# A change to a kernel

A Trainium2 kernel in raw Bass. Each change is traced through the code before it is run; then its result is given, and at the end why.

## The inputs

From the reference program:

~~~python
kernel_name = 'mk_conv_preact_d2_conv_nhwc16_8150a6'
_drawn_inputs = setup_inputs
def setup_inputs(seed: int = 0):
    np.random.seed(seed)
    _w = jnp.asarray
    def _rec_inputs():
        import jax
        import jax.numpy as jnp
        _gk = jax.random.key(seed)
        x = -7.109e-05 + 0.9999 * jax.random.normal(jax.random.fold_in(_gk, 1), (64, 256, 256, 16), jnp.float32)
        return x
    x = _rec_inputs()
    def _L0_conv_setup():
        import jax, jax.numpy as jnp
        import numpy as np
        from jax import lax
        N, H, W, C = (64, 256, 256, 16)
        O, K = (16, 3)
        key = jax.random.key(seed)
        k_in, k_u, k_v, k_w = jax.random.split(key, 4)
        u = jax.random.normal(k_u, (O, K), dtype=jnp.float32) * np.sqrt(2.0 / (O + K)).astype(np.float32)
        v = jax.random.normal(k_v, (O, K), dtype=jnp.float32) * np.sqrt(2.0 / (O + K)).astype(np.float32)
        w = jax.random.normal(k_w, (O, C), dtype=jnp.float32) * np.sqrt(2.0 / (O + C)).astype(np.float32)
        b = jnp.zeros((O,), dtype=jnp.float32)
        inputs = jax.random.normal(k_in, (N, H, W, C), dtype=jnp.float32)
        return {'inputs': inputs, 'u': u, 'v': v, 'w': w, 'b': b}
    _L0_conv_all = _L0_conv_setup()
    _L0_conv_in = {k: v for k, v in _L0_conv_all.items() if k in ('u', 'v', 'w', 'b', )}
    del _L0_conv_all
    def _L1_conv_setup():
        import jax, jax.numpy as jnp
        import numpy as np
        from jax import lax
        N, H, W, C = (64, 256, 256, 16)
        O, K = (16, 3)
        key = jax.random.key(seed)
        k_in, k_u, k_v, k_w = jax.random.split(key, 4)
        u = jax.random.normal(k_u, (O, K), dtype=jnp.float32) * np.sqrt(2.0 / (O + K)).astype(np.float32)
        v = jax.random.normal(k_v, (O, K), dtype=jnp.float32) * np.sqrt(2.0 / (O + K)).astype(np.float32)
        w = jax.random.normal(k_w, (O, C), dtype=jnp.float32) * np.sqrt(2.0 / (O + C)).astype(np.float32)
        b = jnp.zeros((O,), dtype=jnp.float32)
        inputs = jax.random.normal(k_in, (N, H, W, C), dtype=jnp.float32)
        return {'inputs': inputs, 'u': u, 'v': v, 'w': w, 'b': b}
    _L1_conv_all = _L1_conv_setup()
    _L1_conv_in = {k: v for k, v in _L1_conv_all.items() if k in ('u', 'v', 'w', 'b', )}
    del _L1_conv_all
    return {
        "x": x,
        "L0_conv_u": _L0_conv_in["u"],
        "L0_conv_v": _L0_conv_in["v"],
        "L0_conv_w": _L0_conv_in["w"],
        "L0_conv_b": _L0_conv_in["b"],
        "L1_conv_u": _L1_conv_in["u"],
        "L1_conv_v": _L1_conv_in["v"],
        "L1_conv_w": _L1_conv_in["w"],
        "L1_conv_b": _L1_conv_in["b"],
    }
def setup_inputs(seed=0):
    import zlib
    import numpy as np
    out = dict(_drawn_inputs(seed))
    spreads = {'L0_conv_b': (0.0, 0.1), 'L1_conv_b': (0.0, 0.1)}
    factors = {}
    for name, (base, spread) in spreads.items():
        noise = np.random.default_rng([zlib.crc32(name.encode()), seed]).standard_normal(out[name].shape)
        drawn = base * np.exp(spread * noise) if base else spread * noise
        out[name] = jnp.asarray(drawn.astype(out[name].dtype))
    for name, factor in factors.items():
        out[name] = (out[name] * factor).astype(out[name].dtype)
    return out
~~~

## The kernel

This version passes the check below. Lines that stand in the diff are not repeated here, as marked.

~~~python
from contextlib import ExitStack
import numpy as np
import concourse.bass as bass
from concourse import mybir
IMAGES, H, W, C = 64, 256, 256, 16
P = 128
Q = 32
QUADS = 4
EPS = 1e-5
GN_GROUPS = 8
TAPS = 3
# ... lines 12 to 61 stand in the diff
    ACT = mybir.ActivationFunctionType
    AX = mybir.AxisListType
    x_quads = x.rearrange("n (j h) (r w) c -> n r h j (w c)", h=Q, r=QUADS)
    out_quads = out.rearrange("n (j h) (r w) c -> n r h j (w c)", h=Q, r=QUADS)
    with ExitStack() as ctx:
        def sb(name, shape):
            return ctx.enter_context(nc.sbuf_tensor(name, shape, fp32))
        def sem(name):
            return ctx.enter_context(nc.semaphore(name))
# ... lines 71 to 81 stand in the diff
        w0 = sb("scaled0", [P, (2 * NTAP + 2) * Q])
        w1 = [sb(f"scaled1{i}", [P, (NTAP + 1) * Q]) for i in range(2)]
# ... lines 84 to 90 stand in the diff
        small = [sb(f"small{y}", [P, 4]) for y in range(2)]
# ... lines 92 to 98 stand in the diff
        keep = cst[:, CST - 2:CST - 1]
        drop = cst[:, CST - 1:CST]
        const_in = sem("const_in")
        zeros_set = sem("zeros_set")
        build_step = sem("build_step")
        image_in = sem("image_in")
        image_out = sem("image_out")
# ... lines 106 to 113 stand in the diff
        rooted = sem("rooted")
        scaled0 = sem("scaled0")
# ... lines 116 to 132 stand in the diff
            for y in range(2):
                sp.dma_start(par[y][:], params[y]).then_inc(const_in, 16)
            sp.dma_start(cst[:], consts).then_inc(const_in, 16)
            def load(p):
                if p:
                    sp.wait_ge(turned_in, SLOTS * p)
                for r in range(QUADS):
                    sp.dma_start(raw[Q * r:Q * (r + 1), :, :], x_quads[p, r]).then_inc(image_in, 16)
            def halo_of_evens(p):
                sp.wait_ge(turned_in, SLOTS * (p + 1))
                last = QUADS * SLOTS
# ... lines 144 to 150 stand in the diff
                sp.dma_start(t[P - Q:P, 0:QUADS - 1, SLOTS, inner], t[0:Q, 1:QUADS, 0, inner]).then_inc(halo1, 16)
                sp.dma_start(t[P - Q:P, QUADS - 1, SLOTS, inner], t[0:Q, 0, 0, inner]).then_inc(halo1, 16)
            load(0)
            halo_of_evens(0)
            load(1)
            for p in range(IMAGES):
                halo_of_odds(p)
                if p + 1 < IMAGES:
                    halo_of_evens(p + 1)
                if p + 2 < IMAGES:
                    load(p + 2)
        @block.gpsimd
        def _(pool):
            nc.gpsimd.memset(zeros[:], 0.0).then_inc(zeros_set, 1)
            def chunk(d):
                return N0[:, d::SLOTS, 1:1 + H]
            for p in range(IMAGES):
                for d in range(2, SLOTS + 1):
                    pool.wait_ge(turned_in, SLOTS * p + d)
                    if d == 2:
                        if p:
                            pool.wait_ge(reduced0, p)
                    else:
                        pool.wait_ge(folded, FOLDS * p + d - 2)
                    nc.gpsimd.tensor_tensor(fold[:], chunk(1) if d == 2 else fold[:], chunk(d),
# ... lines 176 to 319 stand in the diff
                                     ACT.Identity, bias=center[0]).then_inc(padded0, 1)
            def pad_odds(p):
                act.wait_ge(scaled1, p + 1)
                act.wait_ge(halo1, 16 * HALO1_DMAS * (p + 1))
                t = T1[p % 2]
                nc.scalar.activation(t[:, :, :, 0:HP:H + 1],
                                     zeros[:].rearrange("p (r k a) -> p r k a", a=2, r=QUADS),
                                     ACT.Identity, bias=center[1])
                for part, r, k in ((slice(0, Q), 0, 0), (slice(P - Q, P), QUADS - 1, SLOTS)):
                    ins = nc.scalar.activation(t[part, r, k, 1:1 + H], t[part, r, k, 1:1 + H], ACT.Identity,
# ... lines 330 to 336 stand in the diff
            act.wait_ge(zeros_set, 1)
            for d in range(1, SLOTS + 1):
                stats_of_evens(0, d)
            root(0, 0)
# ... lines 341 to 375 stand in the diff
        def _(dve):
            built = [0]
            def make(instruction):
                built[0] += 1
                instruction.then_inc(build_step, 1)
                dve.wait_ge(build_step, built[0])
            def weights(y):
                wt = par[y][:, 0:Q]
                u = par[y][:, Q:Q * (1 + SIDES)].rearrange("p (s m) -> p s m", s=SIDES)
                v = par[y][:, Q * (1 + SIDES):Q * (1 + SIDES + TAPS)].rearrange("p (i m) -> p i m", i=TAPS)
                taps = w_plain[y][:, 0:NTAP * Q].rearrange("p (t m) -> p t m", m=Q)
                whole = w_plain[y][:, NTAP * Q:(NTAP + 1) * Q]
                make(nc.vector.tensor_tensor(mixed[:], u, wt.unsqueeze(1).to_broadcast([P, SIDES, Q]), ALU.mult))
                for s in range(SIDES):
                    make(nc.vector.tensor_tensor(taps[:, s * TAPS:(s + 1) * TAPS, :], v,
                                                 mixed[:, s, :].unsqueeze(1).to_broadcast([P, TAPS, Q]), ALU.mult))
                make(nc.vector.tensor_reduce(whole, taps.rearrange("p t m -> p m t"), AX.X, ALU.add))
                if y == 0:
                    pad = w_plain[y][:, (NTAP + 1) * Q:(NTAP + 2) * Q]
                    ends = w_plain[y][:, (NTAP + 2) * Q:].rearrange("p (t m) -> p t m", m=Q)
                    for s in range(SIDES):
                        make(nc.vector.tensor_tensor(
                            ends[:, s * TAPS:(s + 1) * TAPS, :], taps[:, s * TAPS:(s + 1) * TAPS, :],
                            keep_side[:, s, :].unsqueeze(1).to_broadcast([P, TAPS, Q]), ALU.mult))
                    make(nc.vector.tensor_reduce(pad, ends.rearrange("p t m -> p m t"), AX.X, ALU.add))
                    make(nc.vector.tensor_tensor(pad, whole, pad, ALU.subtract))
# ... lines 402 to 428 stand in the diff
                instruction.then_inc(norm_step, 1)
                dve.wait_ge(norm_step, steps[0])
# ... lines 431 to 449 stand in the diff
                nc.vector.reciprocal(small[y][:, 0:1], small[y][:, 3:4]).then_inc(inverted, 1)
            def scale_weights(y, p):
                dve.wait_ge(rooted, norms_before(y, p) + 1)
                one = scale[:, y:y + 1]
                step(nc.vector.tensor_scalar(small[y][:, 2:3], small[y][:, 1:2], small[y][:, 1:2],
                                             small[y][:, 3:4], ALU.mult, ALU.mult))
                step(nc.vector.tensor_scalar(small[y][:, 2:3], small[y][:, 2:3], -0.5, 1.5, ALU.mult, ALU.add))
                step(nc.vector.tensor_tensor(one, small[y][:, 2:3], small[y][:, 1:2], ALU.mult))
                if y:
                    nc.vector.tensor_tensor(edge[:], center[1], drop, ALU.mult)
# ... lines 460 to 475 stand in the diff
            for d in range(1, SLOTS + 1):
                turn_in(0, d)
# ... lines 478 to 518 stand in the diff
    a_out, c_out = col[None, :] // C, col[None, :] % C
    perm = np.stack([(c_in == c_out) & (a_in == 1 - s) & (a_out == s) for s in range(SIDES)], 1)
    keep_side = np.stack([np.broadcast_to(a_out == s, (P, Q)) for s in range(SIDES)], 1)
    per = C // GN_GROUPS
    group = (c_in // per == c_out // per) / COUNT
    quad, a = part // Q, part % Q // C
    drop = ((quad == 0) & (a == 0)) | ((quad == QUADS - 1) & (a == 1))
    return np.concatenate([perm.reshape(P, -1), keep_side.reshape(P, -1), group, ~drop[:, None], drop[:, None]],
                          axis=1).astype(np.float32)
def layer_params(u, v, w, b):
    part, col = np.arange(P), np.arange(Q)
    a_in, c_in = part[:, None] % Q // C, part[:, None] % C
    a_out, l = np.broadcast_to(col[None, :] // C, (P, Q)), np.broadcast_to(col[None, :] % C, (P, Q))
    sides = []
    for s in range(SIDES):
        j = a_in - a_out + 2 * s
        sides.append(np.where((j >= 0) & (j < TAPS), u[l, np.clip(j, 0, TAPS - 1)], 0))
    rows = [v[l, i] for i in range(TAPS)]
    return np.concatenate([w[l, c_in], *sides, *rows, b[part % C][:, None]], axis=1).astype(np.float32)
def kernel(x, L0_conv_u, L0_conv_v, L0_conv_w, L0_conv_b, L1_conv_u, L1_conv_v, L1_conv_w, L1_conv_b):
    import concourse.bacc as bacc
    from concourse.bass_utils import run_bass_kernel_spmd
    layers = [[np.asarray(a) for a in q] for q in (
        (L0_conv_u, L0_conv_v, L0_conv_w, L0_conv_b), (L1_conv_u, L1_conv_v, L1_conv_w, L1_conv_b))]
    arrays = {"x": np.ascontiguousarray(x),
              "params": np.ascontiguousarray(np.stack([layer_params(*q) for q in layers])),
              "consts": np.ascontiguousarray(constants())}
    nc = bacc.Bacc("TRN2", target_bir_lowering=False, num_devices=1, dynamic_dma_scratch_size=1024)
    aps = {n: nc.dram_tensor("in_" + n, a.shape, mybir.dt.from_np(a.dtype), kind="ExternalInput").ap()
           for n, a in arrays.items()}
    out = nc.dram_tensor("out", (IMAGES, H, W, C), mybir.dt.float32, kind="ExternalOutput").ap()
    build(nc, aps["x"], aps["params"], aps["consts"], out)
    result = run_bass_kernel_spmd(nc, [{"in_" + n: a for n, a in arrays.items()}], core_ids=[0])
    return result.results[0]["out"]
~~~

## The check

Each version is built for the chip and then run in the instruction-level simulator with its race detector on. The run must end, and the outputs must be finite and agree with the reference within bounds. A version can fail by a data race, a semaphore race, a deadlock, NaN or inf, wrong values, a read of memory that it has not written, or a refusal by the build. The simulator fills memory that was never written with NaN and refuses most reads of bytes that still belong to an earlier tile.

## Change 1, to the kernel above

~~~diff
--- before.py
+++ after.py
@@ -12,50 +12,49 @@
 SIDES = 2
 SLOTS = 8
 HP = H + 2
-ROUNDS = SLOTS
+EACH = 2
+ROUNDS = SLOTS // EACH
 HB = H // Q
 RUN = W // QUADS * C
 BANK = 512
-SETS = 2
-T2_SLOTS = 3
 R_SLOTS = 2
 COUNT = H * W * 2
 NTAP = SIDES * TAPS
+FOLDS = SLOTS - 1
 PRM = Q * (1 + SIDES + TAPS) + 1
 CST = Q * (SIDES + SIDES + 1) + 2
 IN_DMAS, OUT_DMAS, HALO0_DMAS, HALO1_DMAS = QUADS, QUADS, 2, 3
-FOLDS = SLOTS - 1
-EVENS_IN_A = {5: (1,), 6: (2,), 7: (3,)}
-EVENS_IN_B = {0: (4,), 1: (5,), 2: (6,), 3: (7, 8)}
-ODDS_SUM, ODDS_SCALE, ODDS_PAD = 1, 2, 3
-EVENS_REDUCE, EVENS_SUM, EVENS_SCALE, BIAS = 4, 5, 6, 7
-def uses():
-    n, table = 0, {}
-    def take(*key):
-        nonlocal n
-        table[key] = n
-        n += 1
-    take("sum", 0, 0)
-    take("bias", -1)
+ODDS_SUM, ODDS_PAD = 1, 2
+EVENS_SUM = 2
+EVENS_IN_A = {2: (1,), 3: (2, 3)}
+EVENS_IN_B = {0: (4,), 1: (5, 6, 7), 2: (8,)}
+HOOK_AFTER = 2
+def slots_freed(f):
+    if f == 0:
+        return (1,)
+    return (2 * f, 2 * f + 1) if f < ROUNDS - 1 else (2 * f, 2 * f + 1, SLOTS)
+def round_of(y, p, f):
+    before = ROUNDS * (2 * p - (p > 0)) if y == 0 else ROUNDS * (2 * p + 2 - (p == IMAGES - 1))
+    return before + f
+def small_products():
+    order = [("sum", 0, 0)]
     for p in range(IMAGES + 1):
         if p < IMAGES:
-            for e in range(ROUNDS):
-                take("conv", 0, p, e)
-        for e in range(ROUNDS):
-            if p:
-                take("conv", 1, p - 1, e)
-            if e == ODDS_SUM and p < IMAGES:
-                take("sum", 1, p)
-            if e == EVENS_SUM and p + 1 < IMAGES:
-                take("sum", 0, p + 1)
-            if e == BIAS and p < IMAGES:
-                take("bias", p)
-    return table
-USE = uses()
-ORDER = list(USE)
-CONV = {key: n for n, key in enumerate(key for key in ORDER if key[0] == "conv")}
+            order.append(("bias", 0, p))
+        if p:
+            order.append(("bias", 1, p - 1))
+        if p < IMAGES:
+            order.append(("sum", 1, p))
+        if p + 1 < IMAGES:
+            order.append(("sum", 0, p + 1))
+    return {key: n for n, key in enumerate(order)}
+MINI = small_products()
 def norms_before(y, p):
     return 2 * p + y
+def squares_at(kind, p):
+    if kind == "odds":
+        return SLOTS * (2 * p + 1) + (sum(map(len, EVENS_IN_A.values())) if p + 1 < IMAGES else 0)
+    return SLOTS * (2 * p + 1)
 def build(nc, x, params, consts, out):
     fp32 = mybir.dt.float32
     ALU = mybir.AluOpType
@@ -71,11 +70,11 @@
         raw = sb("raw", [P, HB, RUN])
         N0 = sb("evens", [P, QUADS * SLOTS + 1, HP])
         T1 = [sb(f"odds{i}", [P, QUADS, SLOTS + 1, HP]) for i in range(2)]
-        T2 = [sb(f"result{i}", [P, QUADS, H]) for i in range(T2_SLOTS)]
+        T2 = sb("result", [P, QUADS, EACH, H])
         pixels = sb("pixels", [P, HB, RUN])
-        R = [sb(f"relu{i}", [P, QUADS, H]) for i in range(R_SLOTS)]
+        R = [sb(f"relu{i}", [P, QUADS, EACH, H]) for i in range(R_SLOTS)]
         fold = sb("fold", [P, QUADS, H])
-        junk = [sb(f"junk{y}", [P, QUADS, H]) for y in range(2)]
+        junk = sb("junk", [P, QUADS, H])
         par = [sb(f"parameters{y}", [P, PRM]) for y in range(2)]
         cst = sb("constants", [P, CST])
         w_plain = [sb("weights0", [P, (2 * NTAP + 2) * Q]), sb("weights1", [P, (NTAP + 1) * Q])]
@@ -84,7 +83,7 @@
         mixed = sb("mixed", [P, SIDES, Q])
         zeros = sb("zeros", [P, 2 * QUADS * (SLOTS + 1)])
         acc = [sb(f"partial{y}", [P, SLOTS]) for y in range(2)]
-        acc_relu = sb("partial_relu", [P, SLOTS])
+        acc_relu = sb("partial_relu", [P, ROUNDS])
         sums = [sb(f"sums{y}", [P, 2]) for y in range(2)]
         mom = [sb(f"moments{y}", [P, 2]) for y in range(2)]
         center = [mom[y][:, 0:1] for y in range(2)]
@@ -92,7 +91,8 @@
         scale = sb("scale", [P, 2])
         edge = sb("edge", [P, 1])
         bias = sb("bias", [P, 2])
-        ps = [ctx.enter_context(nc.psum_tensor(f"ps{i}", [P, QUADS, BANK], fp32)) for i in range(SETS)]
+        ps_y = ctx.enter_context(nc.psum_tensor("ps_y", [P, QUADS, BANK], fp32))
+        ps_x = ctx.enter_context(nc.psum_tensor("ps_x", [P, QUADS, BANK], fp32))
         perm = cst[:, 0:SIDES * Q].rearrange("p (s m) -> p s m", s=SIDES)
         keep_side = cst[:, SIDES * Q:2 * SIDES * Q].rearrange("p (s m) -> p s m", s=SIDES)
         same_group = cst[:, 2 * SIDES * Q:(2 * SIDES + 1) * Q]
@@ -106,8 +106,6 @@
         turned_in = sem("turned_in")
         halo0 = sem("halo0")
         halo1 = sem("halo1")
-        stats0 = sem("stats0")
-        stats1 = sem("stats1")
         reduced0 = sem("reduced0")
         reduced1 = sem("reduced1")
         norm_step = sem("norm_step")
@@ -116,17 +114,16 @@
         scaled1 = sem("scaled1")
         padded0 = sem("padded0")
         padded1 = sem("padded1")
-        biased = sem("biased")
-        filled = sem("filled")
+        y_filled = sem("y_filled")
+        x_filled = sem("x_filled")
+        mini_filled = sem("mini_filled")
+        mini_read = sem("mini_read")
         inverted = sem("inverted")
-        moments_read = sem("moments_read")
-        evac0 = sem("evac0")
-        evac1 = sem("evac1")
+        added = sem("added")
+        squared = sem("squared")
         relued = sem("relued")
         folded = sem("folded")
         turned_out = sem("turned_out")
-        def psum(*key):
-            return ps[USE[key] % SETS]
         block = ctx.enter_context(nc.Block())
         @block.sync
         def _(sp):
@@ -144,7 +141,7 @@
                 sp.dma_start(N0[Q:P, 0, 1:1 + H], N0[0:P - Q, last, 1:1 + H]).then_inc(halo0, 16)
                 sp.dma_start(N0[0:Q, 0, 1:1 + H], N0[P - Q:P, last, 1:1 + H]).then_inc(halo0, 16)
             def halo_of_odds(p):
-                sp.wait_ge(evac0, ROUNDS * p + 1)
+                sp.wait_ge(added, round_of(0, p, 0) + 1)
                 t = T1[p % 2]
                 inner = slice(1, 1 + H)
                 sp.dma_start(t[0:P - Q, :, SLOTS, inner], t[Q:P, :, 0, inner]).then_inc(halo1, 16)
@@ -176,144 +173,163 @@
                                             ALU.add).then_inc(folded, 1)
         @block.tensor
         def _(pe):
-            def take(*key):
-                if USE[key] < SETS:
-                    return
-                kind, *of = ORDER[USE[key] - SETS]
-                if kind == "conv":
-                    y, p, e = of
-                    pe.wait_ge(evac1 if y else evac0, ROUNDS * p + e + 1)
-                elif kind == "sum":
-                    pe.wait_ge(moments_read, norms_before(*of) + 1)
-                else:
-                    pe.wait_ge(biased, of[0] + 2)
             def group_sums(y, p):
-                take("sum", y, p)
+                n = MINI["sum", y, p]
                 pe.wait_ge(reduced1 if y else reduced0, p + 1)
-                to = psum("sum", y, p)
+                if n:
+                    pe.wait_ge(mini_read, n)
                 for q in range(QUADS):
                     for r in range(QUADS):
-                        done = nc.tensor.matmul(to[Q * q:Q * (q + 1), r, 0:2], same_group[Q * r:Q * (r + 1), :],
+                        done = nc.tensor.matmul(ps_x[Q * q:Q * (q + 1), r, 0:2], same_group[Q * r:Q * (r + 1), :],
                                                 sums[y][Q * r:Q * (r + 1), :], start=True, stop=True)
-                done.then_inc(filled, 1)
-            def bias_of(weights, center_y, to, column, first):
+                done.then_inc(mini_filled, 1)
+            def bias_product(y, p):
+                n = MINI["bias", y, p]
+                pe.wait_ge(scaled1 if y else scaled0, p + 1)
+                pe.wait_ge(mini_read, n)
+                weights = w1[p % 2] if y else w0
                 for q in range(QUADS):
-                    done = nc.tensor.matmul(to[Q * q:Q * (q + 1), 0, column:column + 1],
-                                            weights[0:Q, NTAP * Q:(NTAP + 1) * Q], center_y[0:Q, :],
-                                            start=first, stop=True, skip_group_check=True)
-                return done
-            def biases(p):
-                take("bias", p)
-                to = psum("bias", p)
-                if p >= 0:
-                    pe.wait_ge(scaled1, p + 1)
-                    done = bias_of(w1[p % 2], center[1], to, 0, True)
-                if p + 1 < IMAGES:
-                    pe.wait_ge(scaled0, p + 2)
-                    done = bias_of(w0, center[0], to, 1, p < 0)
-                done.then_inc(filled, 1)
-            def conv0(p, e):
-                take("conv", 0, p, e)
-                if e == 0:
+                    done = nc.tensor.matmul(ps_x[Q * q:Q * (q + 1), 0, 0:1],
+                                            weights[0:Q, NTAP * Q:(NTAP + 1) * Q], center[y][0:Q, :],
+                                            start=True, stop=True)
+                done.then_inc(mini_filled, 1)
+            def conv0(p, f):
+                n = round_of(0, p, f)
+                if n:
+                    pe.wait_ge(relued, n)
+                if f == 0:
                     pe.wait_ge(scaled0, p + 1)
                     pe.wait_ge(padded0, p + 1)
                     pe.wait_ge(halo0, 16 * HALO0_DMAS * (p + 1))
-                to = psum("conv", 0, p, e)
                 for t in range(NTAP):
                     side, i = t // TAPS, t % TAPS
                     for q in range(QUADS):
                         for r in range(QUADS):
-                            at = t if e or q or r else NTAP + 2 + t
-                            nc.tensor.matmul(to[Q * q:Q * (q + 1), r, 0:H],
-                                             w0[Q * r:Q * (r + 1), at * Q:(at + 1) * Q],
-                                             N0[Q * r:Q * (r + 1), SLOTS * q + e + side, i:i + H],
-                                             start=(t == 0), stop=False, skip_group_check=True)
-                if e == 0:
-                    nc.tensor.matmul(to[0:Q, 0, 0:H], w0[0:Q, (NTAP + 1) * Q:(NTAP + 2) * Q],
-                                     center[0][0:Q, :].to_broadcast([Q, H]),
-                                     start=False, stop=False, skip_group_check=True)
+                            k = SLOTS * q + EACH * f + side
+                            rows, part = slice(Q * r, Q * (r + 1)), slice(Q * q, Q * (q + 1))
+                            if f or q or r:
+                                done = nc.tensor.matmul(ps_y[part, r, :], w0[rows, t * Q:(t + 1) * Q],
+                                                        N0[rows, k:k + EACH, i:i + H],
+                                                        start=(t == 0), stop=(t == NTAP - 1))
+                            else:
+                                at = NTAP + 2 + t
+                                nc.tensor.matmul(ps_y[part, r, 0:H], w0[rows, at * Q:(at + 1) * Q],
+                                                 N0[rows, k, i:i + H],
+                                                 start=(t == 0), stop=False, skip_group_check=True)
+                                nc.tensor.matmul(ps_y[part, r, H:EACH * H], w0[rows, t * Q:(t + 1) * Q],
+                                                 N0[rows, k + 1, i:i + H],
+                                                 start=False, stop=False, skip_group_check=True)
+                                if t == 0:
+                                    nc.tensor.matmul(ps_y[part, r, 0:H], w0[rows, (NTAP + 1) * Q:(NTAP + 2) * Q],
+                                                     center[0][rows, :].to_broadcast([Q, H]),
+                                                     start=False, stop=False, skip_group_check=True)
+                    if t == HOOK_AFTER and f == 0:
+                        if n:
+                            pe.wait_ge(added, n)
+                        bias_product(0, p)
+                done.then_inc(y_filled, 1)
+                if n:
+                    pe.wait_ge(added, n)
+                if f == 0:
+                    pe.wait_ge(mini_read, MINI["bias", 0, p] + 1)
                 for side in range(SIDES):
                     for q in range(QUADS):
                         for r in range(QUADS):
-                            done = nc.tensor.matmul(to[Q * q:Q * (q + 1), r, H:2 * H],
-                                                    perm[Q * r:Q * (r + 1), side, :],
-                                                    N0[Q * r:Q * (r + 1), SLOTS * q + e + side, 1:1 + H],
-                                                    start=False, stop=(side == 1), skip_group_check=True)
-                done.then_inc(filled, 1)
-            def conv1(p, e):
-                take("conv", 1, p, e)
-                if e == 0:
+                            k = SLOTS * q + EACH * f + side
+                            done = nc.tensor.matmul(ps_x[Q * q:Q * (q + 1), r, :], perm[Q * r:Q * (r + 1), side, :],
+                                                    N0[Q * r:Q * (r + 1), k:k + EACH, 1:1 + H],
+                                                    start=(side == 0), stop=(side == SIDES - 1))
+                done.then_inc(x_filled, 1)
+            def conv1(p, f):
+                n = round_of(1, p, f)
+                t1 = T1[p % 2]
+                pe.wait_ge(relued, n)
+                if f == 0:
                     pe.wait_ge(scaled1, p + 1)
                     pe.wait_ge(padded1, p + 1)
-                    pe.wait_ge(evac0, ROUNDS * (p + 1))
+                    pe.wait_ge(added, round_of(0, p, ROUNDS - 1) + 1)
                     pe.wait_ge(halo1, 16 * HALO1_DMAS * (p + 1))
-                to = psum("conv", 1, p, e)
-                t1 = T1[p % 2]
                 for t in range(NTAP):
                     side, i = t // TAPS, t % TAPS
                     for r in range(QUADS):
                         for q in range(QUADS):
-                            nc.tensor.matmul(to[Q * r:Q * (r + 1), q, 0:H],
-                                             w1[p % 2][Q * q:Q * (q + 1), t * Q:(t + 1) * Q],
-                                             t1[Q * q:Q * (q + 1), r, e + side, i:i + H],
-                                             start=(t == 0), stop=False, skip_group_check=True)
+                            k = EACH * f + side
+                            done = nc.tensor.matmul(ps_y[Q * r:Q * (r + 1), q, :],
+                                                    w1[p % 2][Q * q:Q * (q + 1), t * Q:(t + 1) * Q],
+                                                    t1[Q * q:Q * (q + 1), r, k:k + EACH, i:i + H],
+                                                    start=(t == 0), stop=(t == NTAP - 1))
+                    if t == HOOK_AFTER:
+                        last_mini = -1
+                        if f == 0:
+                            pe.wait_ge(added, n)
+                            bias_product(1, p)
+                            last_mini = MINI["bias", 1, p]
+                        if f == ODDS_SUM and p + 1 < IMAGES:
+                            pe.wait_ge(added, n)
+                            group_sums(1, p + 1)
+                            last_mini = MINI["sum", 1, p + 1]
+                        if f == EVENS_SUM and p + 2 < IMAGES:
+                            pe.wait_ge(added, n)
+                            group_sums(0, p + 2)
+                            last_mini = MINI["sum", 0, p + 2]
+                done.then_inc(y_filled, 1)
+                pe.wait_ge(added, n)
+                if last_mini >= 0:
+                    pe.wait_ge(mini_read, last_mini + 1)
                 for side in range(SIDES):
                     for r in range(QUADS):
                         for q in range(QUADS):
-                            done = nc.tensor.matmul(to[Q * r:Q * (r + 1), q, H:2 * H],
-                                                    perm[Q * q:Q * (q + 1), side, :],
-                                                    t1[Q * q:Q * (q + 1), r, e + side, 1:1 + H],
-                                                    start=False, stop=(side == 1), skip_group_check=True)
-                done.then_inc(filled, 1)
+                            k = EACH * f + side
+                            done = nc.tensor.matmul(ps_x[Q * r:Q * (r + 1), q, :], perm[Q * q:Q * (q + 1), side, :],
+                                                    t1[Q * q:Q * (q + 1), r, k:k + EACH, 1:1 + H],
+                                                    start=(side == 0), stop=(side == SIDES - 1))
+                done.then_inc(x_filled, 1)
             pe.wait_ge(const_in, 16 * 3)
             group_sums(0, 0)
-            biases(-1)
             for p in range(IMAGES + 1):
                 if p < IMAGES:
-                    for e in range(ROUNDS):
-                        conv0(p, e)
-                for e in range(ROUNDS):
-                    if p:
-                        conv1(p - 1, e)
-                    if e == ODDS_SUM and p < IMAGES:
-                        group_sums(1, p)
-                    if e == EVENS_SUM and p + 1 < IMAGES:
-                        group_sums(0, p + 1)
-                    if e == BIAS and p < IMAGES:
-                        biases(p)
+                    for f in range(ROUNDS):
+                        conv0(p, f)
+                if p:
+                    for f in range(ROUNDS):
+                        conv1(p - 1, f)
+                else:
+                    pe.wait_ge(added, ROUNDS)
+                    group_sums(1, 0)
+                    group_sums(0, 1)
         @block.scalar
         def _(act):
+            squares = [0]
             def root(y, p):
                 act.wait_ge(inverted, norms_before(y, p) + 1)
                 nc.scalar.activation(small[y][:, 1:2], small[y][:, 0:1], ACT.Sqrt).then_inc(rooted, 1)
+            def square(source, to):
+                if squares[0]:
+                    act.wait_ge(squared, squares[0])
+                nc.scalar.activation(junk[:], source, ACT.Square, accum_out=to).then_inc(squared, 1)
+                squares[0] += 1
             def stats_of_evens(p, d):
                 act.wait_ge(turned_in, SLOTS * p + d)
-                if SLOTS * p + d > 1:
-                    act.wait_ge(stats0, SLOTS * p + d - 1)
-                nc.scalar.activation(junk[0][:], N0[:, d::SLOTS, 1:1 + H], ACT.Square,
-                                     accum_out=acc[0][:, d - 1:d]).then_inc(stats0, 1)
-            def relu(y, p, e):
-                key = ("conv", y, p, e)
-                if e == 0:
-                    act.wait_ge(biased, p + 2 if y else p + 1)
-                act.wait_ge(filled, USE[key] + 1)
-                to, got = R[CONV[key] % R_SLOTS][:], psum(*key)[:, :, 0:H]
+                square(N0[:, d::SLOTS, 1:1 + H], acc[0][:, d - 1:d])
+            def stats_of_odds(p, e):
+                act.wait_ge(added, round_of(0, p, e // EACH) + 1)
+                square(T1[p % 2][:, :, e, 1:1 + H], acc[1][:, e:e + 1])
+            def relu(y, p, f):
+                n = round_of(y, p, f)
+                if f == 0:
+                    act.wait_ge(mini_read, MINI["bias", y, p] + 1)
+                act.wait_ge(y_filled, n + 1)
+                to, got = R[n % R_SLOTS][:].rearrange("p q k h -> p q (k h)"), ps_y[:]
                 if y == 0:
                     ins = nc.scalar.activation(to, got, ACT.Relu, bias=bias[:, 0:1],
-                                               accum_out=acc_relu[:, e:e + 1])
+                                               accum_out=acc_relu[:, f:f + 1])
                 else:
                     ins = nc.scalar.activation(to, got, ACT.Relu, bias=bias[:, 1:2])
                 ins.then_inc(relued, 1)
-            def stats_of_odds(p, e):
-                act.wait_ge(evac0, ROUNDS * p + e + 1)
-                if ROUNDS * p + e:
-                    act.wait_ge(stats1, ROUNDS * p + e)
-                nc.scalar.activation(junk[1][:], T1[p % 2][:, :, e, 1:1 + H], ACT.Square,
-                                     accum_out=acc[1][:, e:e + 1]).then_inc(stats1, 1)
             def pad_evens(p):
                 act.wait_ge(scaled0, p + 1)
                 if p:
-                    act.wait_ge(filled, USE["conv", 0, p - 1, ROUNDS - 1] + 1)
+                    act.wait_ge(x_filled, round_of(0, p - 1, ROUNDS - 1) + 1)
                 slots = QUADS * SLOTS + 1
                 nc.scalar.activation(N0[:, :, 0:HP:H + 1],
                                      zeros[:, 0:2 * slots].rearrange("p (k a) -> p k a", a=2),
@@ -330,7 +346,7 @@
                                                scale=keep[part, :], bias=edge[part, :])
                 ins.then_inc(padded1, 1)
             def store(p):
-                act.wait_ge(turned_out, ROUNDS * (p + 1))
+                act.wait_ge(turned_out, SLOTS * (p + 1))
                 for r in range(QUADS):
                     act.dma_start(out_quads[p, r], pixels[Q * r:Q * (r + 1), :, :]).then_inc(image_out, 16)
             act.wait_ge(const_in, 16 * 3)
@@ -341,35 +357,35 @@
             pad_evens(0)
             for p in range(IMAGES + 1):
                 if p < IMAGES:
-                    for e in range(ROUNDS):
-                        relu(0, p, e)
-                        if e:
-                            stats_of_odds(p, e - 1)
-                        if e == 1 and p >= 2:
+                    for f in range(ROUNDS):
+                        if f:
+                            for e in range(EACH * (f - 1), EACH * f):
+                                stats_of_odds(p, e)
+                        if p + 1 < IMAGES:
+                            for d in EVENS_IN_A.get(f, ()):
+                                stats_of_evens(p + 1, d)
+                        relu(0, p, f)
+                        if f == 0 and p >= 2:
                             store(p - 2)
-                        if p + 1 < IMAGES:
-                            for d in EVENS_IN_A.get(e, ()):
-                                stats_of_evens(p + 1, d)
-                for e in range(ROUNDS):
+                    for e in range(SLOTS - EACH, SLOTS):
+                        stats_of_odds(p, e)
+                for f in range(ROUNDS):
+                    if p == IMAGES and f == 1:
+                        store(p - 2)
+                    if p < IMAGES and f == ODDS_PAD:
+                        pad_odds(p)
+                    if p + 1 < IMAGES:
+                        for d in EVENS_IN_B.get(f, ()):
+                            stats_of_evens(p + 1, d)
+                    if p < IMAGES and f == ODDS_SUM:
+                        root(1, p)
+                    if p + 1 < IMAGES:
+                        if f == EVENS_SUM:
+                            root(0, p + 1)
+                        if f == EVENS_SUM + 1:
+                            pad_evens(p + 1)
                     if p:
-                        relu(1, p - 1, e)
-                    if e == 0 and p < IMAGES:
-                        stats_of_odds(p, ROUNDS - 1)
-                    if p == IMAGES and e == 1:
-                        store(p - 2)
-                    if p + 1 < IMAGES:
-                        for d in EVENS_IN_B.get(e, ()):
-                            stats_of_evens(p + 1, d)
-                    if p < IMAGES:
-                        if e == ODDS_SUM:
-                            root(1, p)
-                        if e == ODDS_PAD:
-                            pad_odds(p)
-                        if p + 1 < IMAGES:
-                            if e == EVENS_SUM:
-                                root(0, p + 1)
-                            if e == EVENS_SCALE:
-                                pad_evens(p + 1)
+                        relu(1, p - 1, f)
             store(IMAGES - 1)
             act.wait_ge(image_out, 16 * OUT_DMAS * IMAGES)
         @block.vector
@@ -402,27 +418,27 @@
             def turn_in(p, d):
                 dve.wait_ge(image_in, 16 * IN_DMAS * (p + 1))
                 if p:
-                    dve.wait_ge(filled, USE["conv", 0, p - 1, min(d, ROUNDS - 1)] + 1)
+                    dve.wait_ge(x_filled, round_of(0, p - 1, min(d // EACH, ROUNDS - 1)) + 1)
                 pixels_in = raw[:].rearrange("p j (q k x) -> p q j k x", q=QUADS, x=Q)[:, :, :, d - 1, :]
                 nc.vector.transpose(N0[:, d::SLOTS, 1:1 + H].rearrange("p q (j h) -> p q j h", h=Q),
                                     pixels_in).then_inc(turned_in, 1)
-            def evacuate(y, p, e):
-                key = ("conv", y, p, e)
-                n = ROUNDS * p + e
-                dve.wait_ge(relued, CONV[key] + 1)
-                if y and n >= T2_SLOTS:
-                    dve.wait_ge(turned_out, n - T2_SLOTS + 1)
-                to = T2[n % T2_SLOTS][:] if y else T1[p % 2][:, :, e, 1:1 + H]
-                nc.vector.tensor_tensor(to, psum(*key)[:, :, H:2 * H], R[CONV[key] % R_SLOTS][:],
-                                        ALU.add).then_inc(evac1 if y else evac0, 1)
-            def turn_out(p, e):
-                n = ROUNDS * p + e
-                dve.wait_ge(evac1, n + 1)
-                if e == 0 and p:
+            def add(y, p, f):
+                n = round_of(y, p, f)
+                dve.wait_ge(relued, n + 1)
+                dve.wait_ge(x_filled, n + 1)
+                if y and ROUNDS * p + f:
+                    dve.wait_ge(turned_out, EACH * (ROUNDS * p + f))
+                to = T2[:] if y else T1[p % 2][:, :, EACH * f:EACH * (f + 1), 1:1 + H]
+                nc.vector.tensor_tensor(to, ps_x[:].rearrange("p q (k h) -> p q k h", h=H), R[n % R_SLOTS][:],
+                                        ALU.add).then_inc(added, 1)
+            def turn_out(p, f):
+                dve.wait_ge(added, round_of(1, p, f) + 1)
+                if f == 0 and p:
                     dve.wait_ge(image_out, 16 * OUT_DMAS * p)
-                to = pixels[:].rearrange("p j (q k x) -> p q j k x", q=QUADS, x=Q)[:, :, :, e, :]
-                nc.vector.transpose(to, T2[n % T2_SLOTS][:].rearrange("p q (j h) -> p q j h", h=Q)
-                                    ).then_inc(turned_out, 1)
+                for e in range(EACH):
+                    to = pixels[:].rearrange("p j (q k x) -> p q j k x", q=QUADS, x=Q)[:, :, :, EACH * f + e, :]
+                    nc.vector.transpose(to, T2[:, :, e, :].rearrange("p q (j h) -> p q j h", h=Q)
+                                        ).then_inc(turned_out, 1)
             steps = [0]
             def step(instruction):
                 steps[0] += 1
@@ -431,19 +447,20 @@
             def reduce_partials(y, p):
                 if y == 0:
                     dve.wait_ge(folded, FOLDS * (p + 1))
-                    dve.wait_ge(stats0, SLOTS * (p + 1))
+                    dve.wait_ge(squared, squares_at("evens", p))
                     nc.vector.tensor_reduce(sums[0][:, 0:1], fold[:], AX.XY, ALU.add)
                     nc.vector.tensor_reduce(sums[0][:, 1:2], acc[0][:], AX.X, ALU.add).then_inc(reduced0, 1)
                     return
-                dve.wait_ge(stats1, ROUNDS * (p + 1))
+                dve.wait_ge(squared, squares_at("odds", p))
                 step(nc.vector.tensor_reduce(sums[1][:, 0:1], acc_relu[:], AX.X, ALU.add))
                 step(nc.vector.tensor_tensor(sums[1][:, 0:1], sums[1][:, 0:1], sums[0][:, 0:1], ALU.add))
                 nc.vector.tensor_reduce(sums[1][:, 1:2], acc[1][:], AX.X, ALU.add).then_inc(reduced1, 1)
             def variance(y, p):
-                dve.wait_ge(filled, USE["sum", y, p] + 1)
-                got = psum("sum", y, p)[:, :, 0:2].rearrange("p r a -> p a r")
-                nc.vector.tensor_reduce(mom[y][:], got, AX.X, ALU.add).then_inc(moments_read, 1)
-                dve.wait_ge(moments_read, norms_before(y, p) + 1)
+                n = MINI["sum", y, p]
+                dve.wait_ge(mini_filled, n + 1)
+                nc.vector.tensor_reduce(mom[y][:], ps_x[:, :, 0:2].rearrange("p r a -> p a r"), AX.X,
+                                        ALU.add).then_inc(mini_read, 1)
+                dve.wait_ge(mini_read, n + 1)
                 step(nc.vector.tensor_tensor(small[y][:, 2:3], mom[y][:, 0:1], mom[y][:, 0:1], ALU.mult))
                 step(nc.vector.tensor_scalar(small[y][:, 3:4], mom[y][:, 1:2], small[y][:, 2:3], EPS,
                                              ALU.subtract, ALU.add))
@@ -460,16 +477,10 @@
                     nc.vector.tensor_scalar(w1[p % 2][:], w_plain[1][:], one, None, ALU.mult).then_inc(scaled1, 1)
                 else:
                     nc.vector.tensor_scalar(w0[:], w_plain[0][:], one, None, ALU.mult).then_inc(scaled0, 1)
-            def take_biases(p):
-                dve.wait_ge(filled, USE["bias", p] + 1)
-                got = psum("bias", p)
-                if p >= 0:
-                    ins = nc.vector.tensor_tensor(bias[:, 1:2], par[1][:, PRM - 1:PRM], got[:, 0, 0:1],
-                                                  ALU.subtract)
-                if p + 1 < IMAGES:
-                    ins = nc.vector.tensor_tensor(bias[:, 0:1], par[0][:, PRM - 1:PRM], got[:, 0, 1:2],
-                                                  ALU.subtract)
-                ins.then_inc(biased, 1)
+            def take_bias(y, p):
+                dve.wait_ge(mini_filled, MINI["bias", y, p] + 1)
+                nc.vector.tensor_tensor(bias[:, y:y + 1], par[y][:, PRM - 1:PRM], ps_x[:, 0, 0:1],
+                                        ALU.subtract).then_inc(mini_read, 1)
             dve.wait_ge(const_in, 16 * 3)
             for y in range(2):
                 weights(y)
@@ -478,41 +489,31 @@
             reduce_partials(0, 0)
             variance(0, 0)
             scale_weights(0, 0)
-            take_biases(-1)
             for p in range(IMAGES + 1):
                 if p < IMAGES:
-                    for e in range(ROUNDS):
-                        evacuate(0, p, e)
-                        if e == 0 and p >= 2:
-                            turn_out(p - 2, ROUNDS - 1)
-                        if e and p + 1 < IMAGES:
-                            turn_in(p + 1, e)
-                    if p + 1 < IMAGES:
-                        turn_in(p + 1, SLOTS)
-                for e in range(ROUNDS):
+                    for f in range(ROUNDS):
+                        if f == 0:
+                            take_bias(0, p)
+                        add(0, p, f)
+                        if p + 1 < IMAGES:
+                            for d in slots_freed(f):
+                                turn_in(p + 1, d)
+                for f in range(ROUNDS):
+                    if p and f == 0:
+                        take_bias(1, p - 1)
+                    if p < IMAGES and f == ODDS_SUM:
+                        variance(1, p)
+                        scale_weights(1, p)
+                    if p + 1 < IMAGES and f == EVENS_SUM:
+                        variance(0, p + 1)
+                        scale_weights(0, p + 1)
                     if p:
-                        evacuate(1, p - 1, e)
-                        if p == IMAGES and e == 0:
-                            turn_out(p - 2, ROUNDS - 1)
-                        if e:
-                            turn_out(p - 1, e - 1)
-                    if p < IMAGES:
-                        if e == 0:
-                            reduce_partials(1, p)
-                        if e == ODDS_SUM:
-                            variance(1, p)
-                        if e == ODDS_SCALE:
-                            scale_weights(1, p)
-                        if p + 1 < IMAGES:
-                            if e == EVENS_REDUCE:
-                                reduce_partials(0, p + 1)
-                            if e == EVENS_SUM:
-                                variance(0, p + 1)
-                            if e == EVENS_SCALE:
-                                scale_weights(0, p + 1)
-                        if e == BIAS:
-                            take_biases(p)
-            turn_out(IMAGES - 1, ROUNDS - 1)
+                        add(1, p - 1, f)
+                        turn_out(p - 1, f)
+                    if p < IMAGES and f == ODDS_SUM - 1:
+                        reduce_partials(1, p)
+                    if p + 1 < IMAGES and f == EVENS_SUM - 1:
+                        reduce_partials(0, p + 1)
 def constants():
     part, col = np.arange(P), np.arange(Q)
     a_in, c_in = part[:, None] % Q // C, part[:, None] % C
~~~

### Trace

1. The hunks in order.
 - Constants: `EACH = 2`, `ROUNDS = 4`; the `uses()` table gives way to `round_of`, `MINI` and `squares_at`.
 - Buffers: `T2` is one [P,4,2,256], `R` doubles, there is one `junk`, and `acc_relu` has 4 columns. PSUM becomes `ps_y` and `ps_x`.
 - Semaphores: `stats0/1`, `filled`, `evac0/1`, `biased` and `moments_read` go; `y_filled`, `x_filled`, `mini_filled`, `mini_read`, `added` and `squared` come.
 - SP: the odd halo waits on `added`.
 - PE: two rows per matmul, with sums and biases written into `ps_x`.
 - ACT: all squares share `squared`; `relu`, `store` and the loop order change.
 - DVE: `add`, `turn_out`, `reduce_partials`, `variance`, `take_bias` and the loops change.

2. Space. `T2` falls from 12288 to 8192 bytes per partition, `R` grows from 8192 to 16384, and `junk` falls from 8192 to 4096. The net is zero. `ps_y` and `ps_x` hold 4 banks each, 8 in all, which is the whole of PSUM. A matmul output of 2 x 256 fp32 is 2048 bytes, exactly one bank.

3. Does `round_of` match the PE order? y=0: p=0 starts at 0, p=1 at 4, p=2 at 12. y=1: p=0 starts at 8. PE runs conv0(0) as rounds 0-3, conv0(1) as 4-7, conv1(0) as 8-11, conv0(2) as 12-15. At the end, conv0(63) starts at 500, conv1(62) at 504 and conv1(63) at 4*(128-1)=508. All agree.

4. Does `MINI` match? The table gives sum(0,0)=0, bias(0,0)=1, sum(1,0)=2, sum(0,1)=3, bias(0,1)=4, bias(1,0)=5, sum(1,1)=6, sum(0,2)=7. PE issues bias(0,0) inside conv0(0,0), then the two sums in the `else` branch. For p=1 it issues bias(0,1), then bias(1,0) at f=0, sum(1,1) at f=1 and sum(0,2) at f=2. DVE consumes them in the same order.

5. Can `ps_y` be overwritten early? Round n waits `relued` >= n, so every earlier relu has read it. Can `ps_x`? The permutation phase waits `added` >= n and the last `mini_read`. Round 0 has no earlier add, but waits `mini_read` >= 2. Engines reading one tensor while PE writes the other use different banks.

6. Accumulation in conv0 at f=q=r=0: the first matmul has `start=True` and clears the bank in that quadrant. The `H:EACH * H` matmul with `start=False` then finds clear bits and overwrites, and the center product adds to the first half. This follows the Trainium skill's PSUM page on `has_written`. The permutation phase reopens each bank at side 0, after any mini product has been read.

7. Reuse of `R[n % 2]`: relu n needs `y_filled` n+1. PE reaches that only after round n-1's permutation waited `added` >= n-1, so add n-2 is finished. `T2`: add waits `turned_out` >= 2*(4p+f), both transposes of every earlier round. These close.

8. Evens slots: round f reads k=2f to 2f+2. DVE refills d=1 after round 0, d=2,3 after round 1, d=4,5 after round 2 and d=6,7,8 after round 3. Each `turn_in` waits `x_filled` of its last reading round; for d=8, min(4,3)=3. That is sound.

9. Can the engines deadlock at p=1? At f=1 PE needs `reduced1` for sum(1,1), which DVE issues after add(1,0,0). ACT does `root(1,1)` at f=1 and `pad_odds` at f=2, after DVE's `scale_weights(1,1)` at f=1. The evens square d=8 comes at f=2 before relu(1,0,2), while DVE waits for it at the end of its f=1. No cycle appears.

10. Does the shared `squared` count cover the evens? ACT starts with 8 evens squares. During p=0 it adds 3 evens and 8 odds in the first half, then 5 evens, giving 24. `squares_at("evens", 1)` is 8*3=24 and for p=0 it is 8. Both are right.

11. Does it cover the odds? For p=0, `SLOTS * (2 * p + 1)` is 8, plus 1+2=3 evens, so the wait is for 11. By hand: 8 at the start; f=1 adds odds 0,1 for 10; f=2 adds odds 2,3 and evens 1 for 13; f=3 adds odds 4,5 and evens 2,3 for 17; the closing loop adds odds 6,7 for 19. The whole of `acc[1]` therefore needs 19, and the wait asks for 11.

12. Does another wait on DVE close the gap? Before `reduce_partials(1, 0)` DVE ran add(0,0,3), which waits `relued` >= 4. Relu 3 stands on ACT after square 17, so odds 0-5 are covered. Odds 6 and 7 themselves wait `act.wait_ge(added, round_of(0, p, e // EACH) + 1)`, which is `added` >= 4, so they start after that add. DVE then does `turn_in(1, 6..8)`, which waits on `image_in` and `x_filled` only. The two `step` waits concern `norm_step`, a DVE counter. Nothing orders `accum_out=acc[1][:, 6:7]` and `7:8` against `nc.vector.tensor_reduce(sums[1][:, 1:2], acc[1][:], ...)`.

13. Could the three transposes hide it? They may delay the read past the ACT writes, so p=0 might read finished values, but elapsed time gives no order. At p=63 there are no turn-ins. There the wait is 8*127=1016, exactly the count before any odds square of that image (512 evens + 504 earlier odds), so it gives nothing. The Trainium skill's architecture overview says engines run in parallel and synchronize only through semaphores.

14. Weighing. Slots, round numbering, PSUM reuse and progress hold. The odds threshold is 8 short for every image, leaving the last two accumulator columns unordered between ACT and DVE at image 0. That lack of order exists on every schedule, whereas a read of unwritten columns depends on timing. The forecast is a data race on `partial1`.

Verdict before the run: it fails with a data race (chance of passing: 3 in 100).

### Result

The version failed with a data race.

~~~text
RaceCondition: Single-core race (core 0)
READ(partial1) without proper synchronization with prior op WRITE(partial1) which is Activation instruction #24, but this READ is only synchronized with Activation instructions through #23.
Prior Instruction I-73271 : ACT Activation wait:S[squared]>=17 out=[dt.float32@junk_set:[[1024, 128], [1, 1024]], dt.float32@partial1_set+6:[[8, 128], [1, 1]]] in=[dt.float32@odds0_set+1549:[[9288, 128], [2322, 4], [1, 256]], 0, 1, 0] func=ActivationFunctionType.Square  update:S[squared]++1
Current Instruction I-78623 : DVE TensorReduce wait:S[norm_step]>=7 out=[dt.float32@sums1_set+1:[[2, 128], [1, 1]]] in=[dt.float32@partial1_set:[[8, 128], [1, 8]]] op=AluOpType.add axis=AxisListType.X  update:S[reduced1]++1
~~~

## Trying a fix

Step 11 found this fault: image 0 needs `squared` at 19, but `squares_at("odds", 0)` gives 11. The message's Activation wrote `partial1_set+6`, odd row 6, behind its own wait for 17. The TensorReduce reading all eight columns carries only the `norm_step` wait for 7.

~~~diff
--- before.py
+++ after.py
@@ -54,5 +54,5 @@
 def squares_at(kind, p):
     if kind == "odds":
-        return SLOTS * (2 * p + 1) + (sum(map(len, EVENS_IN_A.values())) if p + 1 < IMAGES else 0)
+        return SLOTS * (2 * p + 2) + (sum(map(len, EVENS_IN_A.values())) if p + 1 < IMAGES else 0)
     return SLOTS * (2 * p + 1)
 def build(nc, x, params, consts, out):
~~~

The odds wait becomes 19 for image 0 and 1024 for image 63, the total number of squares, so both missing columns are ordered before the read. ACT issues those squares before its second-half loop, and they need only adds that DVE has already issued, so no cycle arises. The evens threshold was already exact. The remaining risk is a later fault that the early stop hid, since the run ended in image 0. Chance of passing: 88 in 100.

The patched version passed the check.

The run confirms that the odds threshold was the fault, and the check found no second one behind it; the patched version was not run on a chip. The patch cures the fault and gives up nothing of the change: the read now waits up to the image's last odds square and for no later one. The forecast's "they need only adds" holds for the odds squares apart from the wait of each for the square before it; the evens squares counted in the 19 wait for `turned_in`.

## Why change 1 failed

Where the increments of a shared counter come in issue order, as `act.wait_ge(squared, squares[0])` makes them here, a wait must count the last increment it needs and every one issued before it. The Trainium skill's architecture overview says the engines run in parallel and synchronize only through semaphores, so a chip has the same hazard (not run), though the three transposes may hide it by timing. Before the change a counter for the odds alone protected the read: `dve.wait_ge(stats1, ROUNDS * (p + 1))`.

The trace in hindsight. The forecast was right. Step 11 decided it by counting the squares against the wait, and step 12 ruled out the other waits on DVE. Both hold. The result also agrees with step 13 that the transposes of `turn_in(1, 6..8)` give no order: the checker reported the race for image 0 despite them. Steps 3 to 10 found slots, round numbers, PSUM reuse and progress sound, and the patched version, which differs from the failing one in the threshold alone, passed. The finding did not rest on left-out lines.

To carry over. When separate completion counters are merged into one shared semaphore, recount every wait threshold from the producer's issue order for the first and last image, including the producer's trailing loop, and check what the consumer's other waits really cover.
